# A change to a kernel

A Trainium2 kernel in raw Bass. Each change is traced through the code before it is run; then its result is given, and at the end why.

## The inputs

From the reference program:

~~~python
kernel_name = 'mk_adaln_d2_jaxref_r4_f5d11f'
~~~

The reference program's inputs, by name, type and shape:

~~~text
L0_attn_x: float32 [8, 512, 256]
L0_attn_norm_w: float32 [256]
L0_attn_Wq: float32 [256, 256]
L0_attn_Wk: float32 [256, 256]
L0_attn_Wv: float32 [256, 256]
L0_attn_Wqf: float32 [16, 16]
L0_attn_Wkf: float32 [16, 16]
L0_attn_Wout: float32 [512, 256]
L0_ffn_W_r: float32 [256, 256]
L0_ffn_W_k: float32 [256, 256]
L0_ffn_W_v: float32 [256, 256]
L0_ffn_mu_r: float32 [256]
L0_ffn_mu_k: float32 [256]
L0_c: float32 [8, 256]
L0_wmod: float32 [256, 1536]
L1_attn_w_qkv: float32 [256, 768]
L1_attn_w_proj: float32 [256, 256]
L1_attn_b_proj: float32 [256]
L1_ffn_w1_w: float32 [1024, 256]
L1_ffn_w1_s: float32 [1024]
L1_ffn_w2_w: float32 [1024, 256]
L1_ffn_w2_s: float32 [1024]
L1_ffn_h1_w: float32 [1024, 1024]
L1_ffn_h1_s: float32 [1024]
L1_ffn_h2_w: float32 [1024, 1024]
L1_ffn_h2_s: float32 [1024]
L1_ffn_w3_w: float32 [256, 1024]
L1_ffn_w3_s: float32 [256]
L1_c: float32 [8, 256]
L1_wmod: float32 [256, 1536]
~~~

## The kernel

This version passes the check below. Parts that the changes do not touch are left out, as marked.

~~~python
from contextlib import ExitStack
from dataclasses import dataclass
import numpy as np
import concourse.bass as bass
from concourse import mybir
F32 = mybir.dt.float32
F32R = mybir.dt.float32r
ALU = mybir.AluOpType
ACT = mybir.ActivationFunctionType
AX = mybir.AxisListType
P = 128
B = 8
S = 512
D = 256
NT = S // P
ND = D // P
NH = 16
HD = D // NH
# ... lines 19 to 22 left out
NHID = HID // P
NMOD = 6
# ... lines 25 to 32 left out
R = 32
class Fill:
    def __init__(self, slot, nth, full, free):
        self.slot, self.nth, self.full, self.free, self.before = slot, nth, full, free, []
def tally(order, *names):
    count = {}
    for step in order:
        if step[0] in names:
# ... lines 41 to 54 left out
ATT_WIDTH = (512, 512, 256)
# ... lines 56 to 59 left out
class Layer:
    sync: object
    gpsimd: object
    vector: object
    scalar: object
    tensor: object
    signals: dict
class Kept:
    def __init__(self, nc, ctx):
        def sb(name, shape, dt=F32):
            return ctx.enter_context(nc.sbuf_tensor("c_" + name, shape, dt))
# ... lines 71 to 78 left out
        self.modT = sb("modT", [P, (NMOD + 1) * ND, B])
        self.flag = sb("flag", [1, 2], mybir.dt.int32)
# ... lines 81 to 86 left out
        self.room = {slot: self.ps[:, banks[0]] if len(banks) == 1 else self.ps[:, banks[0]:banks[-1] + 1] for slot, banks in ROOMS.items()}
        self.filled = {slot: ctx.enter_context(nc.semaphore(f"{slot}_full")) for slot in ROOMS}
# ... lines 89 to 94 stand in the diff
PROBS = 4
XR = 3
# ... lines 97 to 105 stand in the diff
    if step[0] == "lin":
        return (2.6, 2.6, 1.7)[step[2]]
    if step[0] == "win":
        return (2.9, 1.5)[step[2]]
    return HOLD0.get(step[0], 0.0)
def needs_layer0(step):
# ... lines 112 to 114 left out
    if name == "stats":
        return [(("last", b - XR, 1), 9.0)]
# ... lines 117 to 123 stand in the diff
        return [(("norm", b), 6.0)]
    if name == "qk":
        return [(("hT", b, 1), 1.4), (("rms", b), 0.5), (("again", QUADS * b - 1), 0.5), (("tk", QUADS * b - 1), 0.5)]
# ... lines 127 to 140 left out
    if name == "lh":
        return [(("lv", n, 2), 1.5)]
    if name == "win":
        return [(("again", n), 1.4)]
    if name == "wv":
# ... lines 146 to 157 stand in the diff
    if name == "out":
        return [(("turn", b, i), 1.4) for i in range(4)] + [(("xg", b), 5.5)]
# ... lines 160 to 166 stand in the diff
        nth = 2 * b + step[2]
# ... lines 168 to 180 stand in the diff
def order_layer0():
    chains = [[] for _ in CHAINS0]
    def queue(i, *steps):
        for step in steps:
# ... lines 185 to 201 stand in the diff
    def slot_for(step):
        name = step[0]
        if name in ("wm", "lin", "win"):
# ... lines 205 to 210 left out
    def ready(step):
# ... lines 212 to 219 left out
        if slot and not (step[0] in ("lv", "wv") and step[2]):
            at = max(at, free[slot])
        if step[0] in ("lin", "win") and len(ring) >= PROBS:
# ... lines 223 to 241 left out
        if step[0] in ("lin", "win"):
# ... lines 243 to 246 left out
def first_layer(nc, ctx, room_ctx, kept, plan, fills, x_in_dram, norm_w, Wq, Wk, Wv, Wqf, Wkf, Wout, W_r, W_k, W_v, mu_r, mu_k, c, wmod, x_mid, next_weights, rope):
# ... lines 248 to 251 left out
    def sb(name, shape, dt=F32):
        return room_ctx.enter_context(nc.sbuf_tensor("a_" + name, shape, dt))
    def sem(name):
        return ctx.enter_context(nc.semaphore("a_" + name))
# ... lines 256 to 260 left out
    ident = identr[:].bitcast(F32)
    bandr = sb("bandr", [P, 512], F32R)
    wqk = sb("wqk", [P, ND, 2 * D])
    wv = sb("wv", [P, ND, D])
# ... lines 265 to 270 left out
    hg = sb("hg", [P, 2, D])
    h = sb("h", [P, NT, D])
    sq = sb("sq", [P, D])
    hT = sb("hT", [P, ND, S])
# ... lines 275 to 280 left out
    raw_next = [sb(f"raw_next{i}", [P, HID]) for i in range(2)]
    staged = [sb(f"staged{i}", [P, 512]) for i in range(2)]
# ... lines 283 to 288 stand in the diff
    wrT = sb("wrT", [P, ND, D])
    wkT = sb("wkT", [P, ND, D])
# ... lines 291 to 293 left out
    modT = sb("modT", [P, NMOD * ND, B])
    ga = sb("ga", [P, D])
    gb = sb("gb", [P, D])
    x = sb("x", [P, XR, NT, D])
    stats = sb("stats", [P, 2, NT, 6])
# ... lines 299 to 304 left out
    xT = sb("xT", [P, ND, S + 2])
# ... lines 306 to 328 left out
    s_setup = sem("dve_setup_step")
    s_ready = sem("weights_ready")
# ... lines 331 to 336 stand in the diff
    w_placed = [sem(f"staged{i}_placed") for i in range(2)]
    lows_zero = sem("low_bits_zeroed")
    low_ready = sem("low_bits_reduced")
    next_x = sem("next_x_loaded")
    x_in = [sem(f"x{i}_loaded") for i in range(XR)]
    dve_step = sem("dve_own_result")
# ... lines 343 to 349 stand in the diff
    sumsq_ready = sem("sumsq_ready")
# ... lines 351 to 358 left out
    pv_done = sem("value_products_done")
    x1_ready = sem("x_after_attention_ready")
# ... lines 361 to 364 left out
    rg_ready = sem("gated_r_ready")
    ka_ready = sem("squared_k_ready")
    x_done = sem("x_half_done")
    x_sent = sem("x_half_sent")
    x_v = x_in_dram.rearrange("b (t p) d -> b p t d", p=P)
    out_v = x_mid.rearrange("b (t p) d -> b p t d", p=P)
    rows = "(k p) n -> p k n"
# ... lines 372 to 375 left out
    def sync(sp):
        sp.dma_start(x[:, 0], x_v[0]).then_inc(x_in[0], 16)
        sp.dma_start(wm, wmod.rearrange(rows, p=P)).then_inc(s_wm, 16)
        for dst, src in ((wqk[:, :, 0:D], Wq.rearrange(rows, p=P)), (wqk[:, :, D:2 * D], Wk.rearrange(rows, p=P)),
                         (wv[:], Wv.rearrange(rows, p=P)), (raw[:, 0], W_r.rearrange(rows, p=P)), (raw[:, 1], W_k.rearrange(rows, p=P)),
                         (raw[:, 2], W_v.rearrange(rows, p=P)), (wout[:], Wout.rearrange(rows, p=P))):
            sp.dma_start(dst, src).then_inc(s_w, 16)
        sp.wait_ge(s_diag, 1)
        for i, w in enumerate((Wqf, Wkf)):
            for e in range(4):
                sp.dma_start(blocks[e * R:e * R + HD, i, e * R:e * R + HD], w).then_inc(s_blocks, 16)
        for b in range(1, XR):
            sp.dma_start(x[:, b], x_v[b]).then_inc(x_in[b], 16)
        for k in range(ND):
            sp.dma_start(cT_next[:, k, :], c_next[:, k * P:(k + 1) * P].rearrange("b p -> p b"), allow_slow_non_contiguous=True).then_inc(next_loaded, 16)
            sp.dma_start(wm_next[k], wmod_next[k * P:(k + 1) * P, :]).then_inc(next_loaded, 16)
        for dst, src in ((kept.s12[:, 0], w1_s), (kept.s12[:, 1], w2_s), (kept.s12[:, 2], h1_s), (kept.s12[:, 3], h2_s),
                         (kept.s3b[:, 0], w3_s), (kept.s3b[:, 1], b_proj)):
            sp.dma_start(dst, src.rearrange("(k p) -> p k", p=P), allow_slow_non_contiguous=True).then_inc(next_loaded, 16)
        def load(i):
            name, m, r = CHUNKS[i]
            w = weight[name]
            if r == 1:
                sp.dma_start(raw_next[i % 2][:], w[m * P:(m + 1) * P, :]).then_inc(raw_loaded[i % 2], 16)
# ... lines 400 to 405 stand in the diff
                         (kept.cossin[:, 0], rope[0].rearrange("(t p) d -> p t d", p=P)),
                         (kept.cossin[:, 1], rope[1].rearrange("(t p) d -> p t d", p=P))):
            sp.dma_start(dst, src).then_inc(rest_loaded, 16)
        def run(step):
            name, b = step[:2]
            if name == "wt":
# ... lines 412 to 414 left out
                sp.wait_ge(w_staged, nth + 1)
                if name == "w3":
                    to = kept.turned[name].rearrange("p (k n) -> p k n", n=D)[:, 4 * half:4 * half + 4, m * P:(m + 1) * P]
                else:
                    to = kept.turned[name][:, HID * m + 512 * half:HID * m + 512 * half + 512].rearrange("p (k n) -> p k n", n=P)
                sp.dma_start(to, staged[nth % 2][:].rearrange("p (k n) -> p k n", n=P)).then_inc(w_placed[nth % 2], 16)
# ... lines 421 to 426 stand in the diff
                sp.dma_start(out_v[b, :, 2 * half:2 * half + 2], x[:, b % XR, 2 * half:2 * half + 2]).then_inc(x_sent, 16)
                if half and b + XR < B:
                    sp.wait_ge(x_sent, 32 * (b + 1))
                    sp.dma_start(x[:, b % XR], x_v[b + XR]).then_inc(x_in[b % XR], 16)
                if half and b == 3:
                    for i in range(3):
                        sp.dma_start(kept.x[:, i], out_v[i]).then_inc(next_x, 16)
        return run
    def gpsimd(pool):
# ... lines 436 to 474 left out
        def run(step):
# ... lines 476 to 480 left out
            elif name == "qk" and b and step[2] == 0:
                u = fills["again", QUADS * b - 1]
                pool.wait_ge(filled[u.slot], u.full)
                nc.gpsimd.memset(nat[:, :, 0, :, HD:HD + 1], 0.0).then_inc(spare_zero, 1)
# ... lines 485 to 491 stand in the diff
                link(nc.gpsimd.tensor_tensor(h[:], h[:], ga[:].unsqueeze(1).broadcast_to([P, NT, D]), ALU.mult))
                nc.gpsimd.tensor_tensor(x[:, b % XR], x[:, b % XR], h[:], ALU.add).then_inc(xg_ready, 1)
            elif name == "lin":
# ... lines 495 to 518 left out
    def vector(dve):
# ... lines 520 to 555 left out
        def arrive(step):
            u = fills[step]
            dve.wait_ge(filled[u.slot], u.full)
            return room[u.slot], freed[u.slot]
# ... lines 560 to 568 left out
        def divide(step, lin):
            here, free = arrive(step)
            g = step[1] % QUADS
            turn = step[1] % 2
# ... lines 573 to 576 left out
            src = here.rearrange("p (t h v) -> p t h v", t=NT, v=R)
# ... lines 578 to 592 left out
        def run(step):
# ... lines 594 to 603 left out
            elif name == "flag":
# ... lines 605 to 608 left out
                nc.vector.tensor_scalar(kept.flag[:, 0:1], lowT[:, 0:1], 0.0, None, ALU.is_gt).then_inc(free, 1)
            elif name == "mod":
                here, free = arrive(step)
                dve.wait_ge(next_loaded, 16 * (2 * ND + 6))
                nc.vector.tensor_copy(kept.modT[:, 0:NMOD * ND].rearrange("p v b -> p (v b)"), here[:, 0:NMOD * ND * B]).then_inc(free, 1)
                u = fills[step]
                dve.wait_ge(freed[u.slot], u.free)
                modulation_setup(nc, dve, link, kept.modT, sgn, mag)
# ... lines 617 to 622 stand in the diff
                dve.wait_ge(x_in[b % XR], 16 * (b // XR + 1))
# ... lines 624 to 630 stand in the diff
                    ins = nc.vector.scalar_tensor_tensor(h[:, t], x[:, b % XR, t], meanvar[:, 0, t, 0:1], hg[:, 0], ALU.subtract, ALU.mult)
                link(ins)
                dve.wait_ge(rstd_ready[0], b + 1)
                for t in range(NT):
                    nc.vector.scalar_tensor_tensor(h[:, t], h[:, t], rstd[:, 0, t:t + 1], hg[:, 1], ALU.mult, ALU.add).then_inc(h_ready, 1)
# ... lines 636 to 638 left out
            elif name == "v":
# ... lines 640 to 642 left out
                if b >= 2 and i == 0:
                    z = QUADS * (b - 1) - 1
                    dve.wait_ge(pv_done, max(summed["lv", z, 2], summed["wv", z, 1]))
                dve.wait_ge(rstd_ready[1], b + 1)
                nc.vector.tensor_tensor(va[:, b % 2, tiles, :, 0:HD], here.rearrange("p (t h d) -> p t h d", t=2, d=HD),
                                        rstd[:, 1, tiles].unsqueeze(2).unsqueeze(3).broadcast_to([P, 2, NH, HD]), ALU.mult).then_inc(va_ready, 1)
                dve.wait_ge(va_ready, 2 * b + i + 1)
                dve.sem_inc(free, 1)
# ... lines 651 to 669 left out
            elif name == "out":
# ... lines 671 to 675 left out
                dve.wait_ge(x1_ready, 2 * b + i + 1)
                dve.sem_inc(free, 1)
# ... lines 678 to 684 left out
            elif name == "xT" and step[2]:
                dve.wait_ge(xT_ready, 2 * b + 2)
                for i in range(2):
# ... lines 688 to 690 left out
                    for k in range(ND):
                        nc.vector.scalar_tensor_tensor(mix[:, i, k], xT[:, k, 1:S + 1], mu[:, i, k:k + 1], mix[:, i, k], ALU.mult, ALU.add).then_inc(mix_ready, 1)
            elif name == "r":
                i = step[2]
# ... lines 695 to 701 stand in the diff
                link(nc.vector.tensor_scalar(ka[:, step[2]], here, 0.0, None, ALU.max))
                dve.sem_inc(free, 1)
                nc.vector.tensor_tensor(ka[:, step[2]], ka[:, step[2]], ka[:, step[2]], ALU.mult).then_inc(ka_ready, 1)
            elif name == "last":
                i = step[2]
                tiles = slice(2 * i, 2 * i + 2)
                dve.wait_ge(rg_ready, 2 * b + i + 1)
                free = gated(step, rg[:, tiles], x[:, b % XR, tiles], x_done)
                dve.wait_ge(x_done, 2 * b + i + 1)
                dve.sem_inc(free, 1)
        return run
    def scalar(act):
        for k in range(ND):
            act.dma_start(cT[:, k, :], c[:, k * P:(k + 1) * P].rearrange("b p -> p b"), allow_slow_non_contiguous=True).then_inc(s_c, 16)
        for dst, src in ((normw[:], norm_w), (mu[:, 0], mu_r), (mu[:, 1], mu_k)):
            act.dma_start(dst, src.rearrange("(k p) -> p k", p=P), allow_slow_non_contiguous=True).then_inc(s_small, 16)
# ... lines 718 to 720 left out
        def arrive(step):
            u = fills[step]
            act.wait_ge(filled[u.slot], u.full)
            return room[u.slot], freed[u.slot]
        def weights_room(step):
            nth = weighted[step]
            if nth > PROBS:
                old = ("lv" if step_of[nth - PROBS][0] == "lin" else "wv",) + step_of[nth - PROBS][1:]
                act.wait_ge(pv_done, summed[old])
            return probs[:, nth % PROBS]
        step_of = {nth: step for step, nth in weighted.items()}
        def run(step):
# ... lines 733 to 736 left out
            elif name == "wt":
                here, free = arrive(step)
                nth = 2 * b + step[2]
                if nth >= 2:
                    act.wait_ge(w_placed[nth % 2], 16 * (nth // 2))
                nc.scalar.copy(staged[nth % 2][:], here).then_inc(w_staged, 1)
                act.wait_ge(w_staged, nth + 1)
# ... lines 744 to 764 stand in the diff
                if b:
                    act.wait_ge(var_ready[1], b)
# ... lines 767 to 772 left out
                act.sem_inc(sumsq_ready, 1)
            elif name == "hT":
                here, free = arrive(step)
                k = step[2]
                nc.scalar.copy(hT[:, k], here).then_inc(hT_ready, 1)
                act.wait_ge(hT_ready, 2 * b + k + 1)
                act.sem_inc(free, 1)
# ... lines 780 to 817 left out
            elif name in ("lv", "wv") and step[2] == (2 if name == "lv" else 1):
                lin = name == "lv"
# ... lines 820 to 847 left out
    def tensor(pe):
# ... lines 849 to 871 left out
        def take(step):
            u = fills[step]
            for last in u.before:
                pe.wait_ge(freed[last.slot], last.free)
            return room[u.slot], filled[u.slot]
# ... lines 877 to 881 left out
        def gate_rows(step, which):
            here, full_sem = take(step)
            for i, v in enumerate(which):
                for k in range(ND):
                    ins = nc.tensor.transpose(here[:, i * D + k * P:i * D + (k + 1) * P],
                                              modT[:, v * ND + k, step[1]:step[1] + 1].broadcast_to([P, P]), ident)
            ins.then_inc(full_sem, 1)
# ... lines 889 to 908 left out
        def turn_quad(step):
# ... lines 910 to 918 left out
            for t in range(NT):
                src = natk(t) if name == "tk" else natq(t)
# ... lines 921 to 958 left out
        def values(step):
# ... lines 960 to 968 left out
            for at, (kb, o, *_) in enumerate(ATT_FILLS[j] if name == "lv" else WIN_FILLS[j]):
                if name == "lv":
                    q, pitch, first = S - kb * P, ATT_WIDTH[j], o
                elif j:
                    q, pitch, first = 192, 192, 0
                else:
                    q, pitch, first = ((192, 192, 0), (192, 192, 768), (P, P, 1536))[at]
# ... lines 976 to 980 left out
        def heads_back(step):
            here, full_sem = take(step)
            lin = step[0] == "lh"
# ... lines 984 to 1004 left out
        def feed(step):
# ... lines 1006 to 1017 left out
            src, w = (mix[:, 0], wrT) if name == "r" else (ka, wvT)
# ... lines 1019 to 1023 left out
        def turn_weights(step):
            here, full_sem = take(step)
# ... lines 1026 to 1033 left out
        def modulate_next(step):
            here, full_sem = take(step)
            pe.wait_ge(next_silu, 1)
            for j in range(NMOD * ND):
# ... lines 1038 to 1043 stand in the diff
            nc.tensor.transpose(here[0:1, 0:P], low[:, 0:1], ident).then_inc(full_sem, 1)
        def run(step):
            name = step[0]
            if name == "wt":
                turn_weights(step)
            elif name == "mod":
                modulate_next(step)
            elif name == "flag":
# ... lines 1052 to 1061 stand in the diff
                turn_norm(step, xn, xn_ready)
            elif name in ("qk", "v"):
# ... lines 1064 to 1078 left out
            elif name == "turn":
                turn_result(step)
            elif name == "out":
                project_out(step)
# ... lines 1083 to 1094 stand in the diff
        return [(("norm", b), 2.0)]
    if name == "proj":
        t = step[2]
        return [(("hT", b), 2.0)] + ([(("proj", b, t - 2), 2.6)] if t >= 2 else [])
# ... lines 1099 to 1120 left out
        half, i = step[2:]
        return [(("xT", b), 3.5)] if i == 0 and half == 0 else [(("up", b, half, i - 2), 3.0)]
    if name in ("h1", "h2"):
        half, i, j = step[2:]
# ... lines 1125 to 1132 left out
def weave(clock, done, chains):
    chains = [list(chain) for chain in chains if chain]
    out = []
    ahead = {x for chain in chains for x in chain}
    def ready(x):
        layer, step = x
# ... lines 1139 to 1155 left out
def maxima(b, g):
    return [("max", b, g, j) for j in range(len(MAX_FILLS))] + [("again", b, g)]
def order_layer1(tail):
# ... lines 1159 to 1161 left out
    def window(*chains, beside=()):
        nonlocal clock
        clock, steps = weave(clock, done, [there(chain) for chain in chains] + [list(beside)])
        o.extend(steps)
    def hidden(b, half):
        return [(name, b, half, i, j) for name in ("h1", "h2") for i in range(4) for j in range(2)]
# ... lines 1168 to 1172 left out
    window([("stats", 0), ("norm", 0)] + projected(0) + [x for g in range(QUADS) for x in maxima(0, g)],
           weighted(0, 0) + [("heads", 0, 1)] + weighted(0, 2), [("ga", 0), ("stats", 1)], beside=[(0, step) for step in tail])
    window([("norm", 1), ("heads", 0, 3), ("turn", 0, 0), ("turn", 0, 1), ("out", 0, 0), ("out", 0, 1), ("xT", 0)], projected(1) + maxima(1, 0) + maxima(1, 1))
# ... lines 1176 to 1182 stand in the diff
    o += [(1, ("last", B - 1, 1, t)) for t in range(2)]
    assert len(set(o)) == len(o)
# ... lines 1185 to 1202 left out
def both_orders():
    first, slots, _ = order_layer0()
    cut = max(i for i, step in enumerate(first) if step[0] in ("lv", "lh", "wv", "wh", "wt", "flag")) + 1
    return [(0, step) for step in first[:cut]] + order_layer1(first[cut:]), slots
def fills_of(plan, slots):
    fills, users = ({}, {}), [[] for _ in range(8)]
    nth, full, free = ({slot: 0 for slot in ROOMS} for _ in range(3))
    for layer, step in plan:
# ... lines 1211 to 1217 stand in the diff
        free[slot] += 2 if name == "proj" else 1
        fill = fills[layer][step] = Fill(slot, nth[slot], full[slot], free[slot])
# ... lines 1220 to 1225 left out
def second_layer(nc, ctx, room_ctx, kept, plan, both_fills, first, x_mid, out):
    fills = both_fills[1]
    def sb(name, shape, dt=F32):
        return room_ctx.enter_context(nc.sbuf_tensor("b_" + name, shape, dt))
    def sem(name):
        return ctx.enter_context(nc.semaphore("b_" + name))
# ... lines 1232 to 1234 left out
    s12, modT, flag, x = kept.s12, kept.modT, kept.flag, kept.x
    ident = identr[:].bitcast(F32)
    causal = causalr[:].bitcast(F32)
    gates = kept.va[:, 1].rearrange("p t h d -> p (t h d)")
    ga = gates[:, 0:2 * D].rearrange("p (v d) -> p v d", v=2)
    gb = gates[:, 2 * D:3 * D]
    stats = sb("stats", [P, 2, NT, 6])
# ... lines 1242 to 1262 left out
    hT = work[:, 1024:2048].rearrange("p (k s) -> p k s", k=ND)
# ... lines 1264 to 1270 left out
    hn_ready = sem("first_norm_tile_ready")
# ... lines 1272 to 1279 left out
    pv_done = sem("value_products_done")
    ga_ready = sem("attention_gates_ready")
    gb_ready = sem("feed_gate_ready")
    xg_ready = sem("x_plus_bias_ready")
    x1_ready = sem("x_after_attention_ready")
# ... lines 1285 to 1291 left out
    x_done = sem("x_half_done")
    x_sent = sem("x_half_sent")
# ... lines 1294 to 1296 left out
    def attention_over(engine):
        engine.wait_ge(first["pv_done"], (len(ATT_FILLS) + len(WIN_FILLS)) * QUADS * B)
# ... lines 1299 to 1305 left out
    def sync(sp):
        def load_weights(*which):
            for name in which:
                w = {"w1": w1T, "w2": w2T, "h1": h1T, "h2": h2T, "w3": w3T}[name]
                form = "p k n -> p (k n)" if name == "w3" else "p m k n -> p (m k n)"
                sp.dma_start(w[:].bitcast(F32).rearrange(form), kept.turned[name]).then_inc(weights_in[name], 16)
        for i in range(2):
# ... lines 1313 to 1329 stand in the diff
                if half and b == B - 1:
                    sp.wait_ge(x_sent, 32 * B)
        return run
    def gpsimd(pool):
# ... lines 1334 to 1338 left out
        def run(step):
# ... lines 1340 to 1343 left out
                    pool.wait_ge(filled[u.slot], u.full)
                    nc.gpsimd.memset(nat[:, :, 0, :, HD:HD + 1], 0.0).then_inc(spare_zero, 1)
# ... lines 1346 to 1352 stand in the diff
                g, j = step[2:]
                nth = (b * QUADS + g) * 3 + j
# ... lines 1355 to 1369 left out
    def vector(dve):
# ... lines 1371 to 1378 left out
        def arrive(step):
            u = fills[step]
            dve.wait_ge(filled[u.slot], u.full)
            return freed[u.slot]
# ... lines 1383 to 1393 left out
        def rotate(b, t):
# ... lines 1395 to 1397 left out
            src = room[slot_of(("proj", b, t))][:, 0].rearrange("p (h d) -> p h d", d=HD)
# ... lines 1399 to 1427 left out
        def split_input(b, half):
            if half == 0:
                dve.wait_ge(hfull_ready, b + 1)
            for k in range(ND):
                src = hfull[:, k, half * HALF:(half + 1) * HALF]
                link(nc.vector.tensor_copy(h2r[:, k, 0], src))
                nc.vector.tensor_tensor(h2r[:, k, 1], src, h2r[:, k, 0].bitcast(F32), ALU.subtract).then_inc(h2_ready, 1)
        def run(step):
# ... lines 1436 to 1449 left out
            elif name == "heads":
                free = arrive(step)
                src = room["misc"].rearrange("p (t h v) -> p t h v", t=NT, v=R)
# ... lines 1453 to 1470 left out
            elif name == "up":
# ... lines 1472 to 1481 left out
                dve.sem_inc(free, 1)
                nc.vector.tensor_copy(act_a[:, i, 0], z).then_inc(a_high, 1)
            elif name in ("h1", "h2") and step[4]:
                half, i = step[2:4]
                nth = ((b * 2 + half) * 2 + (name == "h2")) * 4 + i
                dst = (act_a if name == "h2" else act_b)[:, 2 * i:2 * i + 2]
                dve.wait_ge(gelu_ready, nth + 1)
                z = full[nth % 2].rearrange("p (m s) -> p m s", m=2)
                link(nc.vector.tensor_copy(dst[:, :, 0], z))
                nc.vector.tensor_tensor(dst[:, :, 1], z, dst[:, :, 0].bitcast(F32), ALU.subtract).then_inc(h_split, 1)
# ... lines 1492 to 1498 stand in the diff
        return run
    def scalar(act):
        attention_over(act)
        def arrive(step):
            u = fills[step]
            act.wait_ge(filled[u.slot], u.full)
            return room[u.slot], freed[u.slot]
        def run(step):
            name, b = step[:2]
            if name == "hT":
# ... lines 1509 to 1513 left out
                act.sem_inc(free, 1)
# ... lines 1515 to 1520 left out
            elif name in ("tq", "tk"):
                here, free = arrive(step)
                t = step[2]
                dst = qT if name == "tq" else kT
# ... lines 1525 to 1528 left out
            elif name == "att":
# ... lines 1530 to 1533 left out
                if nth >= 2:
                    act.wait_ge(pv_done, nth - 1)
# ... lines 1536 to 1541 left out
                act.sem_inc(free, 1)
            elif name == "values" and step[3] == 2:
                u = fills["values", b, step[2], 0]
                act.wait_ge(pv_done, 3 * (b * QUADS + step[2] + 1))
                if b + step[2]:
                    v = fills["heads", b, step[2] - 1] if step[2] else fills["heads", b - 1, QUADS - 1]
                    act.wait_ge(filled[v.slot], v.full)
                nc.scalar.copy(sums, room["acc"]).then_inc(freed[u.slot], 1)
# ... lines 1550 to 1569 stand in the diff
                    ins = nc.scalar.activation(hfull[:, k], here[:, k], ACT.Identity, bias=modT[:, 3 * ND + k, b:b + 1], scale=modT[:, 4 * ND + k, b:b + 1])
                ins.then_inc(hfull_ready, 1)
                act.wait_ge(hfull_ready, b + 1)
                act.sem_inc(free, 1)
# ... lines 1574 to 1580 left out
            elif name in ("h1", "h2") and step[4]:
# ... lines 1582 to 1584 left out
                if name == "h1" and i == 0:
                    act.wait_ge(pv_done, min(3 * QUADS * (b + 1) + 6 * (half + 1), 3 * QUADS * B))
# ... lines 1587 to 1595 left out
    def tensor(pe, before):
# ... lines 1597 to 1600 left out
        def take(step):
            u = fills[step]
            for last in u.before:
                pe.wait_ge(freed[last.slot], last.free)
            return room[u.slot], filled[u.slot]
# ... lines 1606 to 1608 left out
        def program(exact):
# ... lines 1610 to 1627 left out
            def turn_nat(step):
# ... lines 1629 to 1632 left out
                src = natq(t) if name == "tq" else natk(t)
# ... lines 1634 to 1667 left out
            def values(step):
# ... lines 1669 to 1689 left out
            def turn_result(step):
                b, i = step[1:]
                here, full_sem = take(step)
# ... lines 1693 to 1697 left out
            def project_out(step):
                b, i = step[1:]
                here, full_sem = take(step)
                u = fills["turn", b, 1]
                pe.wait_ge(freed[u.slot], u.free)
                for t in range(2):
                    for k in range(ND):
# ... lines 1705 to 1717 stand in the diff
                        pe.wait_ge(first[0], first[1] + k // first[2] + 1)
                    for i in range(2):
                        ins = nc.tensor.matmul(dst, view(w[:, m, k]), view(src[:, k, i]),
                                               start=(k == 0 and i == 0), stop=(k == nk - 1 and i == 1))
                return ins
            def gate_up(step):
                b, half, i = step[1:]
                here, full_sem = take(step)
                first = (h2_ready, (b * 2 + half) * ND, 1) if i == 0 else None
# ... lines 1727 to 1731 left out
            def hidden(step):
                name, b, half, i, j = step
                here, full_sem = take(step) if j == 0 else landing(step[:4] + (0,))
                if b + half + i + j == 0:
                    pe.wait_ge(weights_in[name], 16)
                if name == "h1":
                    first = (a_ready, (b * 2 + half) * NHID, 1) if i + j == 0 else None
                    ins = product(here[:, j * HALF:(j + 1) * HALF], h1T, 2 * i + j, act_a, NHID, first)
                else:
                    first = (h_split, (b * 2 + half) * 8, 2) if i + j == 0 else None
                    ins = product(here[:, j * HALF:(j + 1) * HALF], h2T, 2 * i + j, act_b, NHID, first)
                if j:
                    ins.then_inc(full_sem, 1)
# ... lines 1745 to 1757 left out
            for layer, step in rest:
# ... lines 1759 to 1777 left out
                elif name == "heads":
                    heads_back(step)
                elif name == "turn":
# ... lines 1781 to 1788 stand in the diff
                    hidden(step)
                elif name == "last":
# ... lines 1791 to 1799 left out
def layer1(nc, x_mid, w_qkv, w_proj, b_proj, w1_w, w1_s, w2_w, w2_s, h1_w, h1_s, h2_w, h2_s, w3_w, w3_s, c, wmod, rope, out):
# ... lines 1801 to 1803 left out
    turn = next(i for i, (layer, step) in enumerate(plan) if layer)
    with ExitStack() as ctx:
        kept = Kept(nc, ctx)
# ... lines 1807 to 1857 left out
~~~

## The check

Each version is built for the chip and then run in the instruction-level simulator with its race detector on. The run must end, and the outputs must be finite and agree with the reference within bounds. A version can fail by a data race, a semaphore race, a deadlock, NaN or inf, wrong values, a read of memory that it has not written, or a refusal by the build. The simulator fills memory that was never written with NaN and refuses most reads of bytes that still belong to an earlier tile. The race detector takes semaphore waits and drains, with what follows from them, as order. Queue order serves between TensorE's matmuls and transposes, except in the row-tile case below; on another engine it does not order a compute instruction's write after an earlier compute instruction's read, whatever the distance. It also counts as data races, when nothing orders them, two engines on one PSUM bank and 32-partition quadrant, reads included; two matmuls from different row tiles of one tiling mode into one bank and quadrant; and two Pool instructions in which different Q7 cores both read or both write the same 16 partitions, the cores being counted from each operand's start partition. A wait on an engine's compute instruction covers its earlier compute instructions. Most reads of SBUF or PSUM bytes last written under another tensor's name are refused, padding included.

## Change 1, to the kernel above

~~~diff
--- before.py
+++ after.py
@@ -89,6 +89,10 @@
         self.freed = {slot: ctx.enter_context(nc.semaphore(f"{slot}_free")) for slot in ROOMS}
         self.turned = {name: nc.dram_tensor("turned_" + name, (P, n), F32, kind="Internal").ap()
                        for name, n in (("w1", ND * HID), ("w2", ND * HID), ("h1", NHID * HID), ("h2", NHID * HID), ("w3", NHID * D))}
+        self.gate_rows = [nc.dram_tensor(f"gate_rows{i}", (n * ND * B, P), F32, kind="Internal").ap() for i, n in enumerate((NMOD, NMOD + 1))]
+    def gate_row(self, layer, v, b):
+        rows = self.gate_rows[layer].rearrange("(v k b) d -> v b k d", k=ND, b=B)[v, b]
+        return rows.unsqueeze(0).broadcast_to([P, ND, P])
 ROOMS = {"wide": (0, 1, 2, 3), "acc0": (4,), "acc1": (5,), "m0": (6,), "m1": (7,), "low": (0, 1), "high": (2, 3), "acc": (4,), "misc": (5,), "f0": (6,), "f1": (7,)}
 ROOM0 = {"wide": (0, 1, 2, 3), "acc0": (4,), "acc1": (5,), "m0": (6,), "m1": (7,)}
 RING = 4
@@ -97,9 +101,9 @@
 WIN_MAX = (((0, 0, 0, 128), (1, 128, 64, 192), (2, 320, 192, 192)), ((3, 0, 320, 192),))
 WIN_FILLS = (((0, 0, 192), (1, 192, 192), (3, 384, 128)), ((2, 0, 192),))
 COST0 = {"hg": 0.45, "ga": 0.25, "gb": 0.25, "hT": 0.45, "qk": 1.75, "v": 1.75, "tq": 0.45, "tk": 0.45, "fold": 0.9, "wm": 1.6, "again": 0.45,
-         "lin": 1.2, "lv": 1.1, "lh": 0.45, "win": 0.95, "wv": 0.9, "wh": 0.45, "turn": 0.45, "out": 3.5, "xT": 0.45, "wt": 0.45, "mod": 5.0, "flag": 0.2, "r": 1.75, "kk": 1.75, "last": 1.75}
+         "lin": 1.2, "lv": 1.1, "lh": 0.45, "win": 0.95, "wv": 0.9, "wh": 0.45, "turn": 0.45, "out": 3.5, "xT": 0.45, "wt": 0.45, "mod": 5.0, "rows": 0.2, "flag": 0.2, "r": 1.75, "kk": 1.75, "last": 1.75}
 HOLD0 = {"hg": 1.2, "ga": 0.9, "gb": 0.9, "hT": 1.2, "qk": 1.4, "v": 1.5, "tq": 1.3, "tk": 1.3, "fold": 1.4, "again": 1.3, "lh": 2.0, "wh": 1.7,
-         "turn": 1.3, "wt": 1.5, "mod": 1.0, "flag": 1.0, "out": 2.4, "xT": 1.4, "r": 1.3, "kk": 1.4, "last": 2.4}
+         "turn": 1.3, "wt": 1.5, "mod": 1.0, "rows": 1.0, "flag": 1.0, "out": 2.4, "xT": 1.4, "r": 1.3, "kk": 1.4, "last": 2.4}
 def hold_layer0(step):
     if step[0] == "wm":
         return (3.4, 1.7)[step[2]]
@@ -117,7 +121,7 @@
     if name == "hg":
         return [(("norm", b - 1), 0.0)]
     if name == "norm":
-        return [(("stats", b), 3.5), (("hg", b), 1.2), (("xg", b - 1), 5.5)]
+        return [(("stats", b), 3.5), (("xg", b - 1), 5.5)] + ([(("hg", 0), 1.2)] if b == 0 else [])
     if name == "hT":
         return [(("norm", b), 4.0)] + [(("v", b - 1, 1), 0.0)]
     if name == "rms":
@@ -146,12 +150,8 @@
         return [(("win", n, step[2]), (6.8, 3.4)[step[2]]), (("v", q, 1), 1.6)]
     if name == "wh":
         return [(("wv", n, 1), 1.5)]
-    if name == "ga":
-        return [(("out", b - 1, 1), 2.5)]
     if name == "xg":
-        return [(("ga", b), 1.0), (("hT", b, 1), 0.0), (("norm", b), 5.5)]
-    if name == "gb":
-        return [(("r", b - 1, 1), 3.5)]
+        return [(("out", b - 1, 1), 6.0), (("hT", b, 1), 0.0), (("norm", b), 5.5)]
     if name == "turn":
         i = step[2]
         return [((("lh", "wh")[i // 2], QUADS * b + 2 * (i % 2) + 1), 1.8), (("last", b - 1, 1), 2.0)]
@@ -160,7 +160,7 @@
     if name == "xT":
         return [(("out", b, 1), 6.8)]
     if name == "r":
-        return [(("xT", b, 1), 4.2), (("gb", b), 1.0)]
+        return [(("xT", b, 1), 4.2)]
     if name == "kk":
         return [(("xT", b, 1), 6.4)]
     if name == "wt":
@@ -168,13 +168,15 @@
         return ([(("wt", b - 2, 1), 7.0)] if b >= 2 else []) + ([(("wt", (nth - 2) // 2, nth % 2), 4.5)] if nth >= 2 else [])
     if name == "mod":
         return [(("v", 0, 1), 4.0)]
+    if name == "rows":
+        return [(("mod", 0), 12.0)] if step[2] else [(("v", 0, 1), 0.0)]
     if name == "flag":
         return [(("wt", len(CHUNKS) - 1, 1), 3.5)]
     if name == "last":
         return [(("kk", b, 1), 1.5), (("r", b, 1), 2.5)]
     return []
 CHAINS0 = (("stats", "hg", "norm", "hT", "rms", "qk", "v"), ("tq", "tk", "fold", "wm", "again"), ("lin",), ("lv", "lh"), ("win",), ("wv", "wh"),
-           ("ga", "xg", "gb"), ("turn", "out", "xT", "r", "kk", "last"), ("mod", "wt", "flag"))
+           ("xg",), ("turn", "out", "xT", "r", "kk", "last"), ("mod", "rows", "wt", "flag"))
 AHEAD0 = {"stats": -8.8, "hg": -2.35, "norm": 4.0, "hT": 5.5, "rms": -14.65, "qk": -2.05, "v": -5.55, "tq": -7.25, "tk": -7.35, "fold": -0.15,
           "wm": 0.45, "again": -11.95, "lin": 1.2, "lv": 0.75, "lh": -0.55, "win": -15.7, "wv": 0.7, "wh": 1.75, "ga": -6.35, "xg": 9.85, "gb": 2.35,
           "turn": 5.2, "out": 2.9, "xT": 0.25, "r": 3.85, "kk": 12.55, "last": -8.7}
@@ -185,17 +187,19 @@
             first = QUADS * step[1] if step[0] in CHAINS0[0] + CHAINS0[6] + CHAINS0[7] else step[1]
             chains[i].append((first + AHEAD0[step[0]] + (0.2 * step[2] if len(step) > 2 else 0.0), step))
     for b in range(B):
-        queue(0, ("stats", b), ("hg", b), ("norm", b), ("hT", b, 0), ("hT", b, 1), ("rms", b), *(("qk", b, t) for t in range(NT)), ("v", b, 0), ("v", b, 1))
+        queue(0, ("stats", b), *([("hg", 0)] if b == 0 else []), ("norm", b), ("hT", b, 0), ("hT", b, 1), ("rms", b), *(("qk", b, t) for t in range(NT)), ("v", b, 0), ("v", b, 1))
         for n in range(QUADS * b, QUADS * b + QUADS):
             queue(1, ("tq", n), ("tk", n), ("fold", n), ("wm", n, 0), ("wm", n, 1), ("again", n))
             queue(2, ("lin", n, 0), ("lin", n, 1), ("lin", n, 2))
             queue(3, ("lv", n, 0), ("lv", n, 1), ("lv", n, 2), ("lh", n))
             queue(4, ("win", n, 0), ("win", n, 1))
             queue(5, ("wv", n, 0), ("wv", n, 1), ("wh", n))
-        queue(6, ("ga", b), ("xg", b), ("gb", b))
+        queue(6, ("xg", b))
         queue(7, *(("turn", b, i) for i in (0, 2, 1, 3)), ("out", b, 0), ("out", b, 1), ("xT", b, 0), ("xT", b, 1), ("r", b, 0), ("r", b, 1),
               ("kk", b, 0), ("kk", b, 1), ("last", b, 0), ("last", b, 1))
     chains[8] = [(2.0, ("mod", 0))] + [(2.2 + 0.6 * (2 * i + j), ("wt", i, j)) for i in range(len(CHUNKS)) for j in range(2)] + [(30.0, ("flag", 0))]
+    chains[8].insert(5, (chains[8][4][0], ("rows", 0, 1)))
+    chains[8].insert(0, (1.0, ("rows", 0, 0)))
     clock, done, order, slots = 0.0, {}, [], {}
     free = {slot: 0.0 for slot in ROOM0}
     ring = []
@@ -283,6 +287,7 @@
     lows = sb("lows", [P, HID])
     low = sb("low", [P, 2])
     lowT = sb("lowT", [1, P])
+    gate_cols = sb("gate_cols", [(NMOD + 1) * ND * B, P])
     cT_next = sb("cT_next", [P, ND, B])
     cS_next = sb("cS_next", [P, ND, B])
     wout = sb("wout", [P, 2 * ND, D])
@@ -331,6 +336,9 @@
     next_loaded = sem("next_modulation_loaded")
     rest_loaded = sem("next_projections_loaded")
     next_silu = sem("next_silu_ready")
+    next_mod_ready = sem("next_modulation_ready")
+    rows_ready = sem("gate_rows_ready")
+    rows_placed = sem("gate_rows_placed")
     raw_loaded = [sem(f"raw_weights{i}_loaded") for i in range(2)]
     w_staged = sem("weights_staged")
     w_checked = sem("low_bits_collected")
@@ -343,7 +351,8 @@
     pool_step = sem("pool_own_result")
     var_ready = [sem(f"var{i}_ready") for i in range(3)]
     rstd_ready = [sem(f"rstd{i}_ready") for i in range(3)]
-    hg_ready = sem("norm_gates_ready")
+    hg_first = sem("first_norm_gates_ready")
+    hg_ready = sem("norm_gates_loaded")
     ga_ready = sem("attention_gate_ready")
     gb_ready = sem("feed_gate_ready")
     h_ready = sem("h_ready")
@@ -400,6 +409,8 @@
             else:
                 sp.dma_start(raw_next[i % 2][:].rearrange("p (m n) -> p m n", m=r),
                              w[m * r * P:(m + 1) * r * P, :].rearrange("(m p) n -> p m n", p=P)).then_inc(raw_loaded[i % 2], 16)
+        def load_gate(dst, v, b, ready):
+            sp.dma_start(dst.rearrange("p (k d) -> p k d", d=P), kept.gate_row(0, v, b)).then_inc(ready, 16)
         load(0)
         load(1)
         for dst, src in ((kept.wqkv[:], w_qkv.rearrange(rows, p=P)), (kept.wproj[:], w_proj.rearrange(rows, p=P)),
@@ -421,6 +432,25 @@
                 if half and i + 2 < len(CHUNKS):
                     sp.wait_ge(w_checked, i + 1)
                     load(i + 2)
+            elif name == "rows":
+                i = step[2]
+                sp.wait_ge(rows_ready, i + 1)
+                sp.dma_start(kept.gate_rows[i], gate_cols[0:(NMOD + i) * ND * B, :]).then_inc(rows_placed, 16)
+                if i == 0:
+                    sp.wait_ge(rows_placed, 16)
+                    load_gate(ga[:], 2, 0, ga_ready)
+                    load_gate(gb[:], 5, 0, gb_ready)
+            elif name == "rms" and b + 1 < B:
+                sp.wait_ge(rows_placed, 16)
+                sp.wait_ge(h_ready, NT * (b + 1))
+                load_gate(hg[:, 0], 1, b + 1, hg_ready)
+                load_gate(hg[:, 1], 0, b + 1, hg_ready)
+            elif name == "xT" and step[2] and b + 1 < B:
+                sp.wait_ge(x1_ready, 2 * (b + 1))
+                load_gate(ga[:], 2, b + 1, ga_ready)
+            elif name == "kk" and step[2] and b + 1 < B:
+                sp.wait_ge(rg_ready, 2 * (b + 1))
+                load_gate(gb[:], 5, b + 1, gb_ready)
             elif name == "last":
                 half = step[2]
                 sp.wait_ge(x_done, 2 * b + half + 1)
@@ -485,7 +515,7 @@
             elif name == "out" and step[2]:
                 power(2, b)
             elif name == "xg":
-                pool.wait_ge(ga_ready, b + 1)
+                pool.wait_ge(ga_ready, 16 * (b + 1))
                 pool.wait_ge(sumsq_ready, b + 1)
                 u = fills["hT", b, 1]
                 pool.wait_ge(filled[u.slot], u.full)
@@ -617,6 +647,7 @@
                 for k in range(ND):
                     link(nc.vector.tensor_scalar(kept.modT[:, NMOD * ND + k], kept.modT[:, 2 * ND + k], kept.s3b[:, 1, k:k + 1], None, ALU.mult))
                     link(nc.vector.tensor_scalar(kept.modT[:, 5 * ND + k], kept.modT[:, 5 * ND + k], kept.s3b[:, 0, k:k + 1], None, ALU.mult))
+                dve.sem_inc(next_mod_ready, 1)
                 link(nc.vector.tensor_scalar(kept.s12[:, 0], kept.s12[:, 0], 0.5, None, ALU.mult))
                 link(nc.vector.tensor_tensor(kept.s12[:, 1], kept.s12[:, 1], kept.s12[:, 0], ALU.mult))
             elif name == "stats":
@@ -624,7 +655,10 @@
                 statistics(0, x[:, b % XR], range(NT))
                 send_variance(0, 0)
             elif name == "norm":
-                dve.wait_ge(hg_ready, b + 1)
+                if b:
+                    dve.wait_ge(hg_ready, 32 * b)
+                else:
+                    dve.wait_ge(hg_first, 1)
                 if b:
                     dve.wait_ge(xg_ready, b)
                 for t in range(NT):
@@ -695,7 +729,7 @@
                 tiles = slice(2 * i, 2 * i + 2)
                 dve.wait_ge(tanh_ready, 2 * b + i + 1)
                 if i == 0:
-                    dve.wait_ge(gb_ready, b + 1)
+                    dve.wait_ge(gb_ready, 16 * (b + 1))
                 nc.vector.scalar_tensor_tensor(rg[:, tiles], rg[:, tiles], 1.0, gb[:].unsqueeze(1).broadcast_to([P, 2, D]), ALU.add, ALU.mult).then_inc(rg_ready, 1)
             elif name == "kk":
                 here, free = arrive(step)
@@ -744,21 +778,17 @@
                 act.sem_inc(free, 1)
             elif name == "hg":
                 here, free = arrive(step)
-                if b:
-                    act.wait_ge(h_ready, NT * b)
-                nc.scalar.copy(hg[:].rearrange("p v d -> p (v d)"), here).then_inc(hg_ready, 1)
-                act.wait_ge(hg_ready, b + 1)
+                nc.scalar.copy(hg[:].rearrange("p v d -> p (v d)"), here).then_inc(hg_first, 1)
+                act.wait_ge(hg_first, 1)
                 act.sem_inc(free, 1)
-            elif name in ("ga", "gb"):
-                here, free = arrive(step)
-                dst, ready = (ga, ga_ready) if name == "ga" else (gb, gb_ready)
-                if b:
-                    if name == "ga":
-                        act.wait_ge(x1_ready, 2 * b)
-                    else:
-                        act.wait_ge(rg_ready, 2 * b)
-                nc.scalar.copy(dst[:], here[:, 0:D]).then_inc(ready, 1)
-                act.wait_ge(ready, b + 1)
+            elif name == "rows":
+                here, free = arrive(step)
+                i = step[2]
+                n = (NMOD + i) * ND * B
+                if i:
+                    act.wait_ge(rows_placed, 16)
+                nc.scalar.copy(gate_cols[0:n], here[0:n, 0:P]).then_inc(rows_ready, 1)
+                act.wait_ge(rows_ready, i + 1)
                 act.sem_inc(free, 1)
             elif name == "norm":
                 act.wait_ge(h_ready, NT * (b + 1))
@@ -1038,6 +1068,13 @@
                 for k in range(ND):
                     ins = nc.tensor.matmul(here[:, j * B:(j + 1) * B], wm_next[k][:, j * P:(j + 1) * P], cS_next[:, k], start=(k == 0), stop=(k == ND - 1))
             ins.then_inc(full_sem, 1)
+        def turn_gates(step):
+            here, full_sem = take(step)
+            i = step[2]
+            if i:
+                pe.wait_ge(next_mod_ready, 1)
+            src = kept.modT if i else modT
+            nc.tensor.transpose(here[0:(NMOD + i) * ND * B, 0:P], src[:].rearrange("p v b -> p (v b)"), ident).then_inc(full_sem, 1)
         def turn_low(step):
             here, full_sem = take(step)
             pe.wait_ge(low_ready, 1)
@@ -1052,10 +1089,8 @@
                 turn_low(step)
             elif name == "hg":
                 gate_rows(step, (1, 0))
-            elif name == "ga":
-                gate_rows(step, (2,))
-            elif name == "gb":
-                gate_rows(step, (5,))
+            elif name == "rows":
+                turn_gates(step)
             elif name == "hT":
                 turn_norm(step, h, h_ready)
             elif name == "xT":
@@ -1083,12 +1118,12 @@
             elif name in ("r", "kk", "last"):
                 feed(step)
         return run
-    return Layer(sync, gpsimd, vector, scalar, tensor, {"pv_done": pv_done, "x_sent": x_sent, "x_done": x_done, "w_placed": w_placed,
+    return Layer(sync, gpsimd, vector, scalar, tensor, {"pv_done": pv_done, "x_sent": x_sent, "x_done": x_done, "w_placed": w_placed, "rows_placed": rows_placed,
                                                         "next_x": next_x, "rest_loaded": rest_loaded})
 HALF = S // 2
 MAX_FILLS = (((3, 0),), ((2, 0), (0, 384)), ((1, 0),))
 COST = {"hT": 0.9, "proj": 2.6, "tq": 0.45, "tk": 0.45, "max": 1.6, "again": 0.45, "att": 1.2, "values": 1.1, "heads": 0.45, "turn": 0.45,
-        "out": 1.75, "xT": 0.9, "ga": 0.45, "gb": 0.25, "split": 0.0, "stats": 0.0, "norm": 0.0, "up": 0.96, "h1": 1.9, "h2": 1.9, "last": 1.9}
+        "out": 1.75, "xT": 0.9, "ga": 0.0, "split": 0.0, "stats": 0.0, "norm": 0.0, "up": 0.96, "h1": 1.9, "h2": 1.9, "last": 1.9}
 def needs(step):
     name, b = step[:2]
     if name in ("hT", "ga"):
@@ -1176,7 +1211,7 @@
     for b in range(B):
         n, m = b + 1, b + 2
         window(weighted(n, 0), [("split", b, 0)] + [("last", b - 1, 1, t) for t in range(2)] + gated_units(b, 0))
-        window([("heads", n, 1)] + maxima(n, 2) + [("ga", n), ("gb", b)] + maxima(n, 3), hidden(b, 0))
+        window([("heads", n, 1)] + maxima(n, 2) + [("ga", n)] + maxima(n, 3), hidden(b, 0))
         window([("stats", m)] + weighted(n, 2), [("split", b, 1)] + [("last", b, 0, t) for t in range(2)] + gated_units(b, 1))
         window([("norm", m), ("heads", n, 3), ("turn", n, 0), ("turn", n, 1), ("out", n, 0), ("out", n, 1), ("xT", n)],
                projected(m) + maxima(m, 0) + maxima(m, 1), hidden(b, 1))
@@ -1211,7 +1246,7 @@
         name = step[0]
         if layer == 0 and (step not in slots or name in ("lv", "wv") and step[2]):
             continue
-        if layer == 1 and (name in ("split", "stats", "norm") or name in ("values", "last") and step[3] or name in ("h1", "h2") and step[4]):
+        if layer == 1 and (name in ("split", "stats", "norm", "ga") or name in ("values", "last") and step[3] or name in ("h1", "h2") and step[4]):
             continue
         slot = slot_of(step) if layer else slots[step]
         full[slot] += name not in ("values", "lv", "wv")
@@ -1313,17 +1348,31 @@
             sp.wait_ge(first["w_placed"][i], 16 * len(CHUNKS))
         attention_over(sp)
         load_weights("w1", "w2", "h1")
+        def load_attention_gates(b):
+            for i, v in enumerate((2, 6)):
+                sp.dma_start(ga[:, i].rearrange("p (k d) -> p k d", d=P), kept.gate_row(1, v, b)).then_inc(ga_ready, 16)
+        def load_feed_gate(b):
+            sp.dma_start(gb.rearrange("p (k d) -> p k d", d=P), kept.gate_row(1, 5, b)).then_inc(gb_ready, 16)
+        sp.wait_ge(first["rows_placed"], 32)
+        load_attention_gates(0)
+        load_feed_gate(0)
         def load_x(b):
             sp.dma_start(x[:, b % 3], x_v[b]).then_inc(x_in[b % 3], 16)
         def run(step):
             name, b = step[:2]
-            if name == "split" and b + step[2] == 0:
-                sp.wait_ge(first["x_sent"], 32 * B)
-                load_weights("h2", "w3")
+            if name == "split" and step[2] == 0:
+                if b == 0:
+                    sp.wait_ge(first["x_sent"], 32 * B)
+                    load_weights("h2", "w3")
+                if b + 1 < B:
+                    sp.wait_ge(x1_ready, 2 * (b + 1))
+                    load_attention_gates(b + 1)
             elif name == "last" and step[3]:
                 half = step[2]
                 sp.wait_ge(x_done, 2 * b + half + 1)
                 sp.dma_start(out_v[b, :, 2 * half:2 * half + 2], x[:, b % 3, 2 * half:2 * half + 2]).then_inc(x_sent, 16)
+                if half and b + 1 < B:
+                    load_feed_gate(b + 1)
                 if half and b + 3 < B:
                     sp.wait_ge(x_sent, 32 * (b + 1))
                     load_x(b + 3)
@@ -1346,7 +1395,7 @@
             elif name == "stats":
                 power(0, b)
             elif name == "ga":
-                pool.wait_ge(ga_ready, b + 1)
+                pool.wait_ge(ga_ready, 32 * (b + 1))
                 xb = x[:, b % 3]
                 nc.gpsimd.tensor_tensor(xb, xb, ga[:, 1:2, :].broadcast_to([P, NT, D]), ALU.add).then_inc(xg_ready, 1)
             elif name == "att":
@@ -1492,7 +1541,7 @@
             elif name == "last" and step[3]:
                 half = step[2]
                 if half == 0:
-                    dve.wait_ge(gb_ready, b + 1)
+                    dve.wait_ge(gb_ready, 16 * (b + 1))
                 free = gated(("last", b, half, 0), gb.unsqueeze(1), x[:, b % 3, 2 * half:2 * half + 2], x_done)
                 dve.wait_ge(x_done, 2 * b + half + 1)
                 dve.sem_inc(free, 1)
@@ -1550,20 +1599,6 @@
             elif name == "turn":
                 here, free = arrive(step)
                 nc.scalar.copy(oT[:, step[2]], here).then_inc(free, 1)
-            elif name == "ga":
-                here, free = arrive(step)
-                if b:
-                    act.wait_ge(x1_ready, 2 * b)
-                nc.scalar.copy(ga.rearrange("p v d -> p (v d)"), here).then_inc(ga_ready, 1)
-                act.wait_ge(ga_ready, b + 1)
-                act.sem_inc(free, 1)
-            elif name == "gb":
-                here, free = arrive(step)
-                if b:
-                    act.wait_ge(x_done, 2 * b)
-                nc.scalar.copy(gb, here[:, 0:D]).then_inc(gb_ready, 1)
-                act.wait_ge(gb_ready, b + 1)
-                act.sem_inc(free, 1)
             elif name == "xT":
                 here, free = arrive(step)
                 for k in range(ND):
@@ -1705,13 +1740,6 @@
                         ins = nc.tensor.matmul(here[:, t * D:(t + 1) * D], oT[:, k, (2 * i + t) * P:(2 * i + t + 1) * P], wproj[:, k],
                                                start=(k == 0), stop=(k == ND - 1))
                 ins.then_inc(full_sem, 1)
-            def gate_rows(step):
-                here, full_sem = take(step)
-                for i, v in enumerate((2, 6) if step[0] == "ga" else (5,)):
-                    for k in range(ND):
-                        ins = nc.tensor.transpose(here[:, i * D + k * P:i * D + (k + 1) * P],
-                                                  modT[:, v * ND + k, step[1]:step[1] + 1].broadcast_to([P, P]), ident)
-                ins.then_inc(full_sem, 1)
             def product(dst, w, m, src, nk, first):
                 for k in range(nk):
                     if first is not None and k % first[2] == 0:
@@ -1781,8 +1809,6 @@
                     turn_result(step)
                 elif name == "out":
                     project_out(step)
-                elif name in ("ga", "gb"):
-                    gate_rows(step)
                 elif name == "up":
                     gate_up(step)
                 elif name in ("h1", "h2"):
~~~

### Trace

1. The hunks in order.
 - `Kept`: two Internal DRAM tensors `gate_rows0` (96x128) and `gate_rows1` (112x128), and the view `gate_row`.
 - COST0/HOLD0, needs, chains: "ga" and "gb" steps go, "hg" is kept for b=0 only, and "rows" steps 0 and 1 are added.
 - SBUF `gate_cols` [112, 128]; semaphores `next_mod_ready`, `rows_ready`, `rows_placed`, `hg_first`, and `hg_ready` in a new role.
 - Layer 0 sync: store of rows; gate loads at "rows", "rms", "xT", "kk".
 - Pool and vector waits scaled to 16 and 32; scalar copies of ga, gb and later hg removed, "rows" copy added.
 - Tensor: `turn_gates` added, ga/gb transposes removed.
 - Layer 1: "ga" becomes slotless, "gb" is removed, and sync loads replace the scalar copies.

2. Shapes of the rows transpose. `modT` is [P, NMOD*ND, B] = [128, 12, 8], so 96 columns. `kept.modT` is [128, 14, 8], so 112. The destination `here[0:96, 0:P]` or `here[0:112, 0:P]` is 512 bytes in one bank, with `ident` fp32 128x128. The row of (v, k, b) is (v*2+k)*8+b. In `gate_row`, `"(v k b) d -> v b k d"` with k=2, b=8 selects the same row, leaving [k, d]. Then `unsqueeze(0).broadcast_to([P, ND, P])` gives [128, 2, 128], and the destination `"p (k d) -> p k d"` with d=128 matches [128, 2, 128]. Column k*128+d receives modT[d, v*2+k, b], as `gate_rows` did. The values agree. The DMA source repeats, which the Trainium skill allows on its DMA page for a source; the destination names each element once.

3. Who writes modT before rows 0? Previously "hg" at b=0 read `modT` through gate_rows on PE. Does the rows-0 transpose see a finished modT? "rows" 0 needs `("v", 0, 1)`, and "v" needs "hT", hence "norm" and "hg" 0. PE thus issues "hg" 0 before rows 0, and whatever wait covers modT on PE (in setup lines left out, or through `h_ready`) precedes it: "hT" on PE waits h_ready, whose DVE producer reads hg from the finished modT. All 96 columns are written by the same setup, and DVE's later `h_ready` covers its earlier instructions. If `modulation_setup` on DVE is the producer, this closes. The old ga, gb also read modT rows 2 and 5 without a wait of their own in the printed lines.

4. kept.modT for rows 1. DVE at "mod" writes `kept.modT[:, 0:12]`, then `modulation_setup`, then k-loop writes of rows 12, 13 and 10, 11 through `link`, then `dve.sem_inc(next_mod_ready, 1)`. Is that increment early? `link` is used elsewhere as an increment and wait on `dve_step` (`link(ins)` followed by a dependent read), so the queue waits for the last write before the sem_inc. A sequencer increment following a satisfied wait is ordered. PE waits `next_mod_ready` 1. All 14 rows by 8 are written: 0..11 by the copy, 12 and 13 by the loop. Row 12+k is v=6, k, matching `(2, 6)`. The old layer-1 gates read the same v=2, 6, 5.

5. Is kept.modT changed after rows 1 is taken? Rows 10, 11 are scaled before the increment; the lines after it touch `kept.s12` only. Other later writes to kept.modT are not printed, and `modulation_setup` has completed by then.

6. gate_cols reuse. Scalar rows 0 writes 0:96, rows_ready 1. SP waits 1, stores, rows_placed 16. Scalar rows 1 waits rows_placed 16 before overwriting: the WAR closes. `act.wait_ge(rows_ready, 2)` then frees the slot. SP waits rows_ready 2 and stores `kept.gate_rows[1]`, rows_placed 32. Can both stores be in flight on one semaphore? SP waits 16 in i==0 before going on, so 16 and 32 are exact.

7. Does `wait_ge(rows_placed, 16)` at "rms" meet order? SP runs steps in plan order. rms 0: is it ahead of "rows" 0 on SP? "rows" 0 needs `("v", 0, 1)`; "rms" needs norm and sits before qk and v in chain 0. So SP meets ("rms", 0) before ("rows", 0, 0) if SP iterates all steps. At rms 0, `b + 1 < B`, so SP waits `rows_placed` >= 16, whose only incrementing DMA is issued by SP itself later in `rows`. Chain 0 in queue order: stats, hg, norm, hT, hT, rms, qk×4, v 0, v 1. ("v", 0, 1) comes after ("rms", 0) in that chain. Is the chain sorted otherwise?

8. Sorting. Entries carry `first + AHEAD0[...]`, with rms at -14.65 and v at -5.55; these are priorities, but chains may be consumed head first. Lines 205 to 241 are left out. `needs_layer0` decides readiness: "rows" 0 needs v 0 1. "v" needs are in the left-out lines 127 to 140, and those may or may not name rms; DVE's "v" waits `rstd_ready[1]` b+1, which the rms step feeds. Since queue(0) appends rms before v and chains are lists consumed as such (`chains[8].insert` relies on position too), rms 0 goes before v 0 1 and so before rows 0.

9. Does SP's run receive "rms" steps at plan position? The diff puts the branch `elif name == "rms" and b + 1 < B:` in sync's run, dispatched from the plan by lines 1807 to 1857, not printed. Every engine's run takes steps of the plan; scalar's "norm" and others suggest all steps pass to all engines. The "rms" step is in `order`, since slotless steps such as "stats" appear there too, as `step not in slots` shows.

10. Could the wait be met otherwise? `rows_placed` is incremented only by `sp.dma_start(kept.gate_rows[i], ...)` in "rows". SP's queue is in order and blocks at the wait. With rms 0 first, the store is never issued. Then ga_ready stays 0, `pool.wait_ge(ga_ready, 16)` never passes, and norm 1 waits hg_ready 32 for ever. The hunk context also prints `if name == "rms":` with `return [(("norm", b), 6.0)]`, and "qk" needs `(("rms", b), 0.5)`. So rms 0 depends on norm 0 only and precedes qk 0, while v 0 1 stands last in the same chain. Nothing printed moves rows 0 ahead of rms 0.

11. Remaining places, briefly.
 - hg: loads for b+1 wait h_ready 4(b+1), two DMAs of 16 give 32(b+1), and norm b waits 32b. Closed.
 - ga: loads after x1_ready 2(b+1), but Pool also reads ga at "xg". That read precedes x1 through xg_ready only if the DVE "out" step waits on it, and that line is left out.
 - gb: DVE is the only printed reader, and rg_ready 2(b+1) covers it.
 - Layer 1: `load_feed_gate(b + 1)` follows `x_done` 2b+2, which covers gb's reader. ga loads follow x1_ready. Semaphores reach 32(b+1) and 16(b+1), matching the readers.
 - "gates" lies in `kept.va[:, 1]`, and `attention_over(sp)` precedes the loads.

12. SBUF growth: `gate_cols` is 512 bytes per partition. The total cannot be formed from the printed lines.

13. Weighing: the arithmetic of rows, counts and shapes agrees, and the overwrites found are guarded. The one place that does not close is SP at rms 0. It blocks on a store that SP itself issues at the later step rows 0, which the schedule can place only after v 0 1. This holds whatever the timing, since it lies in SP's program order. A hang is forecast; the doubt left is the unprinted scheduler body.

Verdict before the run: it deadlocks (chance of passing: 14 in 100).

### Result

The version deadlocked.

~~~text
DeadlockException: Deadlock detected!
simulate(): machine quiescent with 6 timeline(s) still parked — deadlock:
  Core 0: SP waits for an instruction of its own.
  The program has branches, so an instruction said to be still to come may never run.
  Core 0: SP is stuck at I-89 (EventSemaphore, just before kernel.py:413): a_gate_rows_placed (Sem142) is 0 and must be >= 16. SP I-93 (DMACopy, kernel.py:438) would add 16, but comes 3 instructions after this wait, on the same engine; 1 more instruction would add to it.
  Core 0: PL is stuck at I-461 (EventSemaphore, just before kernel.py:522): a_attention_gate_ready (Sem165) is 0 and must be >= 16. SP I-95 (DMACopy, kernel.py:413) would add 16, but comes 4 instructions after I-89, where SP is stuck; 7 more instructions would add to it.
  Core 0: DVE is stuck at I-1746 (EventSemaphore, just before kernel.py:681): m1_full (Sem104) is 2 and must be >= 4. PE I-10550 (Matmult, kernel.py:932) would add 1, but comes 2 instructions after I-10548, where PE is stuck; 211 more instructions would add to it.
  Core 0: ACT is stuck at I-6443 (Activation, kernel.py:819): a_rstd1_ready (Sem161) is 0 and must be >= 1. PL I-466 (TensorTensor, kernel.py:498) would add 1, but comes 3 instructions after I-461, where PL is stuck; 7 more instructions would add to it.
  Core 0: PE is stuck at I-10548 (EventSemaphore, just before kernel.py:932): m1_free (Sem115) is 1 and must be >= 2. ACT I-6445 (EventSemaphore, just before kernel.py:819) would add 1, but comes 1 instruction after I-6443, where ACT is stuck; 207 more instructions would add to it.
~~~

## Trying a fix

Steps 7 to 10 found it: SP's wait at I-89 needs the 16 from its own I-93. PL's `xg` at I-461 also precedes I-466, which ACT needs, so `rows` 0 is put before `norm` 0 in the plan, ahead of both `xg` 0 and `rms` 0. The `ga` reload likewise belongs at `out`, ahead of `xg`.

~~~diff
--- before.py
+++ after.py
@@ -122,5 +122,5 @@
         return [(("norm", b - 1), 0.0)]
     if name == "norm":
-        return [(("stats", b), 3.5), (("xg", b - 1), 5.5)] + ([(("hg", 0), 1.2)] if b == 0 else [])
+        return [(("stats", b), 3.5), (("xg", b - 1), 5.5)] + ([(("hg", 0), 1.2), (("rows", 0, 0), 0.0)] if b == 0 else [])
     if name == "hT":
         return [(("norm", b), 4.0)] + [(("v", b - 1, 1), 0.0)]
@@ -170,5 +170,5 @@
         return [(("v", 0, 1), 4.0)]
     if name == "rows":
-        return [(("mod", 0), 12.0)] if step[2] else [(("v", 0, 1), 0.0)]
+        return [(("mod", 0), 12.0)] if step[2] else [(("hg", 0), 0.0)]
     if name == "flag":
         return [(("wt", len(CHUNKS) - 1, 1), 3.5)]
@@ -446,5 +446,5 @@
                 load_gate(hg[:, 0], 1, b + 1, hg_ready)
                 load_gate(hg[:, 1], 0, b + 1, hg_ready)
-            elif name == "xT" and step[2] and b + 1 < B:
+            elif name == "out" and step[2] and b + 1 < B:
                 sp.wait_ge(x1_ready, 2 * (b + 1))
                 load_gate(ga[:], 2, b + 1, ga_ready)
~~~

With `rows` 0 between `hg` 0 and `norm` 0, the store and both first gate loads precede SP's `rms` 0 and need nothing from Pool's `xg` 0. `mod` still needs `v` 0 1, so the weight chain keeps its start. Loading `ga` at `out` waits for the same `x1_ready` count and precedes the next `xg`. The risks are the unprinted slot choice, PE's setup wait for `modT`, the SBUF total and a fault that the early hang hid. Chance of passing: 75 in 100.

The patched version failed with a data race.

~~~text
RaceCondition: Single-core race (core 0)
WRITE(c_x) without proper synchronization with prior op READ(c_x) which is DVE instruction #791, but this WRITE is only synchronized with DVE instructions through #790.
Prior Instruction I-3275 : DVE TensorScalarPtr wait:S[b_rstd0_ready]>=1 out=[dt.float32@b_work_set:[[4096, 128], [1, 256]]] in=[dt.float32@c_x_set:[[3072, 128], [1, 256]], dt.float32@b_meanvar_set:[[16, 128], [1, 1]], dt.float32@b_rstd_set:[[8, 128], [1, 1]]] op0=AluOpType.subtract reverse0=False op1=AluOpType.mult reverse1=False apply_transpose=False is_tensor_scalar_addr=False is_scalar_tensor_tensor=False is_tensor_tensor_scan=False negate_second_output=False  update:S[b_first_norm_tile_ready]++1
[cut]
~~~

### A second try, on top of the first

The deadlock is gone, and a race that it hid now shows. DVE #791 reads `c_x` in layer 1's first `norm`: it waits for `b_rstd0_ready` >= 1 and adds 1 to `b_first_norm_tile_ready`. The write is synchronized only through #790. The message is cut before the writer's name; it is likely Pool's `tensor_tensor` at `ga`, which adds the bias into `x` in place and had seen DVE only up to the variance behind that rstd. Before change 1, `ga_ready` came from ACT's copy, likely ordered behind `hT` and so behind the norm. A DMA from DRAM now raises `ga_ready` and carries no such order; plan order alone does not bind two engines. Pool has to wait for the `NT` norm tiles of each b, which `hn_ready` counts. Layer 0's `xg` keeps its own wait on `hT`.

~~~diff
--- before.py
+++ after.py
@@ -1397,4 +1397,5 @@
             elif name == "ga":
                 pool.wait_ge(ga_ready, 32 * (b + 1))
+                pool.wait_ge(hn_ready, NT * (b + 1))
                 xb = x[:, b % 3]
                 nc.gpsimd.tensor_tensor(xb, xb, ga[:, 1:2, :].broadcast_to([P, NT, D]), ALU.add).then_inc(xg_ready, 1)
~~~

Each norm tile's read of `x` ends before its increment of `hn_ready`, so the count `NT * (b + 1)` covers all four reads. `norm` precedes `ga` in the plan by `needs`, so the wait should not form a cycle, and later increments come from DVE behind those counted. The count rests on one increment per tile, as the message shows for one. Another order lost with ACT's gate copies may still show later in layer 1. Chance of passing: 77 in 100.

The patched version passed the check.

The run confirms that the patched version ends without a deadlock, race or wrong values; it was not run on a chip. The patch cures both faults. In the plan `norm` 0 now follows `rows` 0, which fixes their order more tightly than `xg` and `rms` ask. The move of the `ga` reload to `out` was not tested alone and no run showed it necessary; SP's `x1_ready` wait now precedes its steps between `out` and `xT`. That ACT's copy was ordered behind `hT` remains a guess at left-out lines. The second message is cut before the writer's name; that the writer was Pool's addition in layer 1 rests on the run that passed once that addition had the one added wait.

## Why change 1 failed

An in-order queue must not wait for an increment that stands behind the wait, on its own queue or through other queues that wait in turn. The code and the first message give the rule. Before the change PE and ACT made each gate row in place, and no step of SP stood between `modT` and a gate. A chip would hang too: the Trainium skill's page on debugging hangs lists an unsatisfiable set of semaphore waits as a cause.

Both cycles came from the need of `rows` 0 for `("v", 0, 1)`. The patch cuts them with stated needs: `rows` 0 needs only `hg` 0, `norm` 0 needs `rows` 0, and `rms` and `xg` both need `norm`.

The second fault has another rule: a write in place must be ordered, by a wait or by what follows from waits, after the last read of the old bytes on the other engine. In layer 1 Pool's addition into `x` had `ga_ready` as its printed wait, and that semaphore now tells of a load. The wait on `hn_ready` names the reader itself.

The trace in hindsight. The forecast was right. Steps 7 to 10 decided it: SP meets `rms` 0 before the store it waits for. Step 13 is false in "The one place that does not close is SP at rms 0": Pool's `ga_ready` wait also stands ahead of the rstd increment that the "v" steps before `rows` 0 need, and layer 1's "ga" step did not close either. Step 10 treated Pool's park only as a consequence of SP's.

Steps 8, 9 and 13 rested on the left-out scheduler body and dispatch; the first message settles that SP executes `rms` 0 first. Step 10's "stands last in the same chain" holds for batch 0 only, since the chain goes on with batch 1.

Step 11 checked the reloads of layer 1's gates but not Pool's write of `x` there, whose `ga_ready` wait now follows a DMA instead of the PE and ACT steps. The second run stopped on a race over that tensor, and the patched version, with one more wait at this place, passed. Step 11's doubt about Pool's read of `ga` in layer 0 showed no race in the patched version, where the reload still waits for the same `x1_ready` count.

To carry over. When a producer becomes a DMA issued on a queue that also waits for it, make the schedule put the producer's step ahead of the waiting one on that queue, and check every other engine whose in-order queue holds a new wait ahead of an increment that the producer's own step needs. Then ask of each semaphore whose producer changed what else its old producer had ordered, such as reads of a tensor that the waiter overwrites.
